# A change to a kernel

A Trainium2 kernel in Tile for eight cores. Each change is traced through the code before it is run; then its result is given, and at the end why.

## The inputs

From the reference program:

~~~python
kernel_name = 'mk_adj_ffn_d1_adj_256_592363'
~~~

The reference program's inputs, by name, type and shape, before any split over the cores:

~~~text
x: bfloat16 [2708, 256]
adj: bfloat16 [2708, 2708]
L0_gnn_gat_W: bfloat16 [3, 256, 256]
L0_gnn_gat_a: bfloat16 [3, 512, 1]
L0_gnn_edge_Wih: bfloat16 [768, 256]
L0_gnn_edge_Whh: bfloat16 [768, 256]
L0_gnn_edge_bih: bfloat16 [768]
L0_gnn_edge_bhh: bfloat16 [768]
L0_gnn_node_Wih: bfloat16 [768, 256]
L0_gnn_node_Whh: bfloat16 [768, 256]
L0_gnn_node_bih: bfloat16 [768]
L0_gnn_node_bhh: bfloat16 [768]
L0_ffn_Wr: bfloat16 [256, 8]
L0_ffn_br: bfloat16 [8]
L0_ffn_W1: bfloat16 [8, 256, 512]
L0_ffn_b1: bfloat16 [8, 512]
L0_ffn_W2: bfloat16 [8, 512, 256]
L0_ffn_b2: bfloat16 [8, 256]
L0_ffn_gamma: bfloat16 [256]
L0_ffn_beta: bfloat16 [256]
~~~

## The kernel

This version passes the check below.

~~~python
import contextlib
import ml_dtypes
import numpy as np
import concourse.bass as bass
from concourse import mybir
from concourse.alu_op_type import AluOpType as OP
from concourse.masks import make_identity
from concourse.mybir import ActivationFunctionType as AF
N, H, NH, F, E = 2708, 256, 3, 512, 8
R = 340
NB = 22
RT = [(0, 128), (128, 128), (256, 84)]
BIG = 1e30
GROUP = [list(range(8))]
f32, bf = mybir.dt.float32, mybir.dt.bfloat16
UNITS = [(t, i, 128, [(i, 128 * t, 0, 128)]) for t in range(2) for i in range(NH)]
UNITS += [(2, 3, 126, [(0, 256, 0, 84), (1, 256, 84, 42)]), (3, 4, 126, [(1, 298, 0, 42), (2, 256, 42, 84)])]
def cb(b):
    return 128 * b if b < 21 else N - 128
def input_shard_spec():
    return {}
def _consts():
    c = np.zeros((128, 5 * 128 + 168), np.float32)
    for u in UNITS:
        for i, r0, p0, n in u[3]:
            for row in (i, 6 + i):
                c[row, 128 * u[1] + p0 : 128 * u[1] + p0 + n] = 1.0
    for k, u in enumerate(UNITS[6:]):
        pat = c[:, 640 + 84 * k : 724 + 84 * k]
        pat[:] = 1.0
        for i, r0, p0, n in u[3]:
            for j in range(n):
                pat[p0 + j, r0 - 256 + j] = 0.0
    d = np.zeros((128, 128 + 7), np.float32)
    d[:, 0:128] = np.eye(128)
    for g in range(4):
        for i in range(3):
            for l in range(2):
                d[32 * g + 3 * l + i, 128 + i] = -1.0
                d[32 * g + 6 + 3 * l + i, 128 + 3 + i] = -1.0
        d[32 * g + 12, 128 + 6] = 1.0
    return c.astype(ml_dtypes.bfloat16), d
def kernel(tc, ins, outs):
    nc = tc.nc
    V, S, G, T, Y = nc.vector, nc.scalar, nc.gpsimd, nc.tensor, nc.sync
    x, adj, out = ins["x"], ins["adj"], outs[0]
    AXX = mybir.AxisListType.X
    pid = nc.partition_id()
    last = pid // 7
    def within(e, lo, hi):
        return nc.s_assert_within(e, lo, hi, skip_runtime_bounds_check_because="pid is below 8")
    start = [within(pid * R + 128 * t - last * 12, 0, N - RT[t][1]) for t in range(3)]
    start42 = within(pid * R + 298 - last * 12, 0, N - 42)
    lnst = [within(pid * 384 + 128 * t - last * (2688 + 128 * t - 2580), 0, N - 128) for t in range(3)]
    shift = within(12 - last * 12, 0, 12)
    cblob_d, cblobf_d = (nc.inline_tensor(c, name=f"cblob{k}") for k, c in enumerate(_consts()))
    with (
        contextlib.ExitStack() as stack,
        tc.sbuf_pool(name="w", bufs=1) as w,
        tc.sbuf_pool(name="ov", bufs=1) as ov,
        tc.sbuf_pool(name="tmp", bufs=2) as tmp,
        tc.psum_pool(name="ps", bufs=4) as ps,
        tc.psum_pool(name="pg", bufs=2) as pg,
        tc.psum_pool(name="pa", bufs=1) as pa,
    ):
        def bank(name, dt=f32):
            return ps.tile([128, 512 if dt == f32 else 1024], dt, name=name, tag="sc")
        ENG = mybir.EngineType
        stack.enter_context(tc.manual_schedule(engines={ENG.PE, ENG.Activation, ENG.DVE, ENG.Pool, ENG.SP}))
        X6 = w.tile([128, 6, H], bf, name="X6")
        G.memset(X6[:, 5, :], 0.0)
        gw = w.tile([128, NH, 2, H], bf, name="gw")
        S.dma_start(out=gw[:], in_=ins["L0_gnn_gat_W"][:, :, :].rearrange("i (h p) g -> p i h g", p=128))
        aq = w.tile([12, 128], bf, name="aq")
        S.dma_start(out=aq[:], in_=ins["L0_gnn_gat_a"][:, :, :].rearrange("i (q p) o -> (i q) (p o)", p=128))
        for t in range(3):
            Y.dma_start(out=X6[:, t, :], in_=x[bass.ds(lnst[t], 128), :])
        A_r = [w.tile([128, N], bf, name=f"A_r{t}") for t in range(3)]
        for t, (o, n) in enumerate(RT):
            Y.dma_start(out=A_r[t][0:n, :], in_=adj[bass.ds(start[t], n), :])
        cbl = w.tile([128, 808], bf, name="cbl")
        cblf = w.tile([128, 135], f32, name="cblf")
        Y.dma_start(out=cblf[:], in_=cblobf_d[:, :])
        Y.dma_start(out=cbl[:], in_=cblob_d[:, :])
        identf, comb = cblf[:, 0:128], cblf[:, 128:135]
        gsh = w.tile([96, 4, H], bf, name="gsh")
        for k, nm in enumerate(["edge_Wih", "edge_Whh", "node_Wih", "node_Whh"]):
            for g in range(3):
                Y.dma_start(out=gsh[32 * g : 32 * g + 32, k], in_=ins["L0_gnn_" + nm][bass.ds(within(pid * 32 + 256 * g, 0, 736), 32), :])
        for t, (o, n) in enumerate(RT):
            Y.dma_start(out=X6[0:n, 3 + t, :], in_=x[bass.ds(start[t], n), :])
        brow = w.tile([2, 2, 2, 512], bf, name="brow")
        for k in range(2):
            G.memset(brow[:, k, 1], 0.0)
        for k, g_ in enumerate(["edge", "node"]):
            bih, bhh = ins[f"L0_gnn_{g_}_bih"], ins[f"L0_gnn_{g_}_bhh"]
            for j, b_ in enumerate((bih, bhh)):
                Y.dma_start(out=brow[j : j + 1, k, 0, :], in_=b_[0:512].unsqueeze(0))
                Y.dma_start(out=brow[j : j + 1, k, 1, 256 * j : 256 * j + 256], in_=b_[512:768].unsqueeze(0))
        ident = w.tile([128, 128], bf, name="ident")
        make_identity(nc, ident[:])
        ones = w.tile([128, 128], bf, name="ones")
        G.memset(ones[:], 1.0)
        nhalf = w.tile([128, 4], f32, name="nhalf")
        G.memset(nhalf[:], -0.5)
        noti = w.tile([128, 128], bf, name="noti")
        V.tensor_scalar(out=noti[:], in0=ident[:], scalar1=-1.0, scalar2=1.0, op0=OP.mult, op1=OP.add)
        warm = w.tile([128, 1], f32, name="warm")
        S.activation(out=warm[:], in_=ones[:, 0:1], func=AF.Exp)
        zp = pg.tile([128, 512], f32, name="zp", tag="g")
        V.memset(zp[:], 0.0)
        esend = w.tile([12, 176 + 12 + R], f32, name="esend")
        vown = w.tile([128, 3, 26], bf, name="vown")
        dcol = w.tile([128, 3], f32, name="dcol")
        G.memset(vown[:, :, 12:13], 0.0)
        G.memset(vown[:, :, 25:26], 1.0)
        G.memset(dcol[:], 0.0)
        G.memset(esend[:], 0.0)
        mv = w.tile([128, 6, 2], f32, name="mv")
        rstd = w.tile([128, 6], f32, name="rstd")
        hh = w.tile([128, 6, H], bf, name="hh")
        def rsqrt(dst, src, p, k):
            G.tensor_scalar(out=dst, in0=src, scalar1=1e-5, scalar2=None, op0=OP.add)
            G.tensor_tensor(out=dst, in0=dst, in1=nhalf[0:p, 0:k], op=OP.pow)
        def layer_stats(src, mvs, rs, k):
            st6 = tmp.tile([128, k, 6], f32, name=f"st{k}")
            for t in range(k):
                V.bn_stats(out=st6[:, t], in_=src[:, t])
            for t in range(k):
                V.bn_aggr(out=mvs[:, t], in_=st6[:, t])
            rsqrt(rs, mvs[:, :, 1], 128, k)
        def norm_rows(t):
            V.tensor_scalar(out=hh[:, t], in0=X6[:, t], scalar1=mv[:, t, 0:1], scalar2=rstd[:, t : t + 1], op0=OP.subtract, op1=OP.mult)
        def gather(dst, src, pat):
            with tc.collective(replica_groups=GROUP, shared_outs=[dst], sems=1) as cc:
                inc = cc.remote_dma_broadcast_einops(dst, src, remote_sem=cc.sems[0], repeat=pat)
                cc.wait_inc(cc.sems[0], 16, acquire=[dst])
        A_T = w.tile([128, NB, R], bf, name="A_T")
        P_T = ov.tile([128, NB, R], bf, name="P_T", offset=0)
        M_T = ov.tile([128, NB, R], bf, name="M_T", offset=14976)
        dup = 128 - (N - 21 * 128)
        CH = ((0, 8), (8, 8), (16, 6))
        dj = w.tile([128, 128], bf, name="dj")
        def adj_diag(t):
            o, n = RT[t]
            dia = A_r[t][0:n, bass.ds(start[t], n)]
            V.tensor_tensor_reduce(out=dj[0:n, 0:n], in0=dia, in1=ident[0:n, 0:n], scale=1.0, scalar=0.0, op0=OP.mult, op1=OP.add, accum_out=dcol[0:n, t : t + 1])
            V.tensor_tensor(out=dia, in0=dia, in1=noti[0:n, 0:n], op=OP.mult)
        def adj_T(t, c):
            o, n = RT[t]
            b0, nb = CH[c]
            tp = bank("tpa", bf)
            tp3 = tp[:].rearrange("p (b c) -> p b c", b=8)
            for b in range(b0, b0 + nb):
                T.transpose(tp3[:, b - b0, 0:n], A_r[t][0:n, cb(b) : cb(b) + 128], ident[0:n, 0:n])
            dst = A_T[:, b0 : b0 + nb, o : o + n]
            (V.tensor_copy if c == 2 and t else S.copy)(dst, tp3[:, 0:nb, 0:n])
            if c == 2:
                G.memset(A_T[0:dup, 21, o : o + n], 0.0)
        def adj_masks(t, c, m_eng):
            o, n = RT[t]
            b0, nb = CH[c]
            src = A_T[:, b0 : b0 + nb, o : o + n]
            V.tensor_scalar(out=P_T[:, b0 : b0 + nb, o : o + n], in0=src, scalar1=0.0, scalar2=None, op0=OP.is_gt)
            m_eng.tensor_scalar(out=M_T[:, b0 : b0 + nb, o : o + n], in0=src, scalar1=0.0, scalar2=None, op0=OP.is_lt)
        def logits(cols, blocks=range(NB)):
            for m, Z_T in enumerate((P_T, M_T)):
                for b in blocks:
                    j = b % 4
                    T.matmul(zp[32 * j : 32 * j + 13, cols], lhsT=vb[:, b, 13 * m : 13 * m + 13], rhs=Z_T[:, b, cols], start=(m == 0 and b < 4), stop=(m == 1 and b + 4 >= NB), tile_position=(0, 32 * j))
        vall = w.tile([128, 8, 3, 26], bf, name="vall")
        hall = w.tile([128, 8, 3, H], bf, name="hall", tag="hall")
        vb = vall[:].rearrange("p s t k -> p (s t) k")
        hb = hall[:].rearrange("p s t k -> p (s t) k")
        L = ov.tile([12, 8, 182 + R], f32, name="L", offset=91264)
        if True:
            layer_stats(X6[:, 0:3], mv[:, 0:3], rstd[:, 0:3], 3)
            aqp = bank("aqp", bf)
            T.transpose(aqp[:, 0:12], aq[:], ident[0:12, 0:12])
            WT = ov.tile([128, NH, 2, 2, 128], bf, name="WT", offset=42240)
            wt_flat = WT[:].rearrange("p i a b c -> p (i a b c)")
            tpw = [bank(f"tpw{k}", bf) for k in range(2)]
            k = 0
            for i in range(NH):
                for a_ in range(2):
                    for b_ in range(2):
                        T.transpose(tpw[k // 6][:, 128 * (k % 6) : 128 * (k % 6) + 128], gw[:, i, b_, 128 * a_ : 128 * a_ + 128], ident[:])
                        k += 1
            aT = w.tile([128, 12], bf, name="aT")
            V.tensor_copy(aT[:], aqp[:, 0:12])
            S.copy(wt_flat[:, 0:768], tpw[0][:, 0:768])
            S.copy(wt_flat[:, 768:1536], tpw[1][:, 0:768])
            xtp = bank("xtp", bf)
            for t in range(3):
                for b_ in range(2):
                    T.transpose(xtp[:, 128 * (2 * t + b_) : 128 * (2 * t + b_) + 128], X6[:, t, 128 * b_ : 128 * b_ + 128], ident[:])
            xT = w.tile([128, 6, 128], bf, name="xT")
            S.copy(xT[:], xtp[:, 0:768].rearrange("p (k c) -> p k c", k=6))
            wap = bank("wap")
            for b_ in range(2):
                for i in range(NH):
                    for a_ in range(2):
                        T.matmul(wap[:, 6 * b_ + i : 6 * b_ + i + 4 : 3], lhsT=WT[:, i, a_, b_], rhs=aT[:, 4 * i + a_ : 4 * i + a_ + 3 : 2], start=(a_ == 0), stop=(a_ == 1))
            wahl = w.tile([128, 2, 12], bf, name="wahl")
            wap3 = wap[:, 0:12].rearrange("p (b k) -> p b k", b=2)
            V.tensor_copy(wahl[:, :, 0:6], wap3)
            V.tensor_tensor(out=wahl[:, :, 6:12], in0=wap3, in1=wahl[:, :, 0:6], op=OP.subtract)
            adj_diag(0)
            vp = bank("vp")
            for t in range(3):
                for b_ in range(2):
                    T.matmul(vp[:, 12 * t : 12 * t + 12], lhsT=xT[:, 2 * t + b_], rhs=wahl[:, b_], start=(b_ == 0), stop=(b_ == 1))
            for b_ in range(2):
                T.matmul(vp[:, 36:48], lhsT=ones[:], rhs=wahl[:, b_], start=(b_ == 0), stop=(b_ == 1))
            vp4 = vp[:, 0:48].rearrange("p (t h k) -> p t h k", t=4, h=2)
            vhi = w.tile([128, 4, 6], f32, name="vhi")
            V.tensor_copy(vhi[:], vp4[:, :, 0])
            vs4 = w.tile([128, 4, 6], f32, name="vs4")
            V.tensor_tensor(out=vs4[:], in0=vp4[:, :, 1], in1=vhi[:], op=OP.add)
            vf = w.tile([128, 3, 6], f32, name="vf")
            V.tensor_tensor(out=vf[:], in0=mv[:, 0:3, 0:1].broadcast_to([128, 3, 6]), in1=vs4[:, 3:4].broadcast_to([128, 3, 6]), op=OP.mult)
            V.tensor_tensor(out=vf[:], in0=vs4[:, 0:3], in1=vf[:], op=OP.subtract)
            V.tensor_tensor(out=vf[:], in0=vf[:], in1=rstd[:, 0:3].unsqueeze(2).broadcast_to([128, 3, 6]), op=OP.mult)
            vfp = vf[:].rearrange("p t (s i) -> p t s i", s=2)
            vo = vown[:, :, 0:12].rearrange("p t (s l i) -> p t s l i", s=2, l=2)
            V.tensor_copy(vo[:, :, :, 0], vfp)
            V.tensor_tensor(out=vo[:, :, :, 1], in0=vfp, in1=vo[:, :, :, 0], op=OP.subtract)
            V.tensor_copy(vown[:, :, 13:19], vown[:, :, 6:12])
            V.tensor_copy(vown[:, :, 19:25], vown[:, :, 0:6])
            hflat = hall[:].rearrange("p s t k -> p s (t k)")
            vflat = vall[:].rearrange("p s t k -> p s (t k)")
            adj_T(0, 0)
            adj_T(0, 1)
            adj_T(0, 2)
            for t in range(3):
                norm_rows(t)
            adj_diag(1)
            with tc.collective(replica_groups=GROUP, shared_outs=[vflat, hflat], sems=2) as cc:
                cc.remote_dma_broadcast_einops(vflat, vown[:].rearrange("p t k -> p (t k)"), remote_sem=cc.sems[0], repeat="R p f -> S p R f")
                cc.remote_dma_broadcast_einops(hflat, hh[:, 0:3].rearrange("p t k -> p (t k)"), remote_sem=cc.sems[1], repeat="R p f -> S p R f")
                cc.wait_inc(cc.sems[0], 16, acquire=[vflat])
                for c in range(3):
                    adj_masks(0, c, V)
                for c in range(3):
                    adj_T(1, c)
                adj_diag(2)
                for c in range(3):
                    adj_masks(1, c, V)
                for c in range(3):
                    adj_T(2, c)
                logits(slice(0, 256))
                for c in range(3):
                    adj_masks(2, c, V)
                logits(slice(256, R))
                cc.wait_inc(cc.sems[1], 16, acquire=[hflat])
            zs = w.tile([128, R], f32, name="zs")
            V.tensor_copy(zs[:], zp[:, 0:R])
            ez = bank("ez")
            ez3 = ez[:, 0:21].rearrange("p (t k) -> p t k", t=3)
            V.memset(ez[:, 14:21], 0.0)
            for t, (o, n) in enumerate(RT):
                T.matmul(ez3[0:n, t], lhsT=zs[:, o : o + n], rhs=comb, start=True, stop=True)
            nef = w.tile([128, 3, 6], f32, name="nef")
            z6 = w.tile([128, 3, 6], f32, name="z6")
            V.tensor_copy(z6[:], ez3[:, :, 0:6])
            V.scalar_tensor_tensor(out=nef[:], in0=z6[:], scalar=0.2, in1=z6[:], op0=OP.mult, op1=OP.min)
            ehl = w.tile([128, 3, 2, 6], bf, name="ehl")
            V.tensor_copy(ehl[:, :, 0], nef[:])
            V.tensor_tensor(out=ehl[:, :, 1], in0=nef[:], in1=ehl[:, :, 0], op=OP.subtract)
            etp, etf = bank("etp", bf), bank("etf")
            for t in range(3):
                T.transpose(etf[0:6, 128 * t : 128 * t + 128], nef[:, t], identf)
            for t in range(3):
                T.transpose(etp[0:12, 128 * t : 128 * t + 128], ehl[:, t].rearrange("p l i -> p (l i)"), ident[:])
            esf, esb = esend[0:6, 176:], esend[:, 0:176].bitcast(bf)
            V.tensor_copy(esf[:, bass.ds(shift, R)], etf[0:6, 0:R])
            V.tensor_copy(esb[:, bass.ds(shift, R)], etp[0:12, 0:R])
            gather(L[:], esend[:, 6:], "R p f -> S p R f")
        gT = ov.tile([128, 8, 4, 2, 3, 32], bf, name="gT", offset=78976)
        gTo = w.tile([128, 4, 2, 3, 32], bf, name="gTo")
        tpg = bank("tpg", bf)
        for k in range(4):
            for b_ in range(2):
                T.transpose(tpg[:, 96 * (2 * k + b_) : 96 * (2 * k + b_) + 96], gsh[:, k, 128 * b_ : 128 * b_ + 128], ident[0:96, 0:96])
        S.copy(gTo[:].rearrange("p k b g f -> p (k b g f)"), tpg[:, 0:768])
        gather(gT[:].rearrange("p s k b g f -> p s (k b g f)"), gTo[:].rearrange("p k b g f -> p (k b g f)"), "R p f -> S p R f")
        def gTv(k, b_, g0, g1):
            return gT[:, :, k, b_, g0:g1].rearrange("p s g f -> p g s f")
        hT = w.tile([128, 2, 3, 128], bf, name="hT")
        nsT = w.tile([128, 2, R], bf, name="nsT")
        def neighbour_sum(b_, evac):
            nsp = pa.tile([128, 512], f32, name=f"nsp{b_}", tag=["rz", "nn"][b_])
            for b in range(NB):
                T.matmul(nsp[:, 0:R], lhsT=hb[:, b, 128 * b_ : 128 * b_ + 128], rhs=A_T[:, b], start=(b == 0), stop=(b == NB - 1))
            evac(nsT[:, b_], nsp[:, 0:R])
        for t in range(2):
            V.tensor_scalar(out=A_r[t][:], in0=A_r[t][:], scalar1=0.0, scalar2=BIG, op0=OP.is_le, op1=OP.mult)
        layer_stats(X6[:, 3:6], mv[:, 3:6], rstd[:, 3:6], 3)
        Lf = L[0:6, :, 182:]
        ebs = [ov.tile([128, 8 * R], f32, name=f"eb{k}", offset=46336 + 10880 * k) for k in range(3)]
        Ld = tc.dram_tile([6, 8 * R], f32, name="Ld")
        Y.dma_start(out=Ld[:, :].rearrange("i (s c) -> i s c", s=8), in_=Lf)
        def e_load(s, dst):
            for i, r0, p0, m in next(u for u in UNITS if u[1] == s)[3]:
                Y.dma_start(out=dst[p0 : p0 + m], in_=Ld[i, :].partition_broadcast(m))
        def e_broadcast(s, dst):
            for k in range(8):
                eb = bank("eb")
                T.matmul(eb[:, 0:R], lhsT=cbl[0:12, 128 * s : 128 * s + 128], rhs=L[:, k, 0 : R // 2].bitcast(bf), start=True, stop=True)
                (V.tensor_copy if k % 2 and s == 0 else S.copy)(dst[:, R * k : R * k + R], eb[:, 0:R])
        e_load(2, ebs[2])
        Y.dma_start(out=A_r[2][84:126, :], in_=adj[bass.ds(start[2], 42), :])
        b1q = w.tile([32, 128], bf, name="b1q")
        Y.dma_start(out=b1q[:], in_=ins["L0_ffn_b1"][:, :].rearrange("e (q p) -> (e q) p", p=128))
        Wrb = w.tile([128, 2, E], bf, name="Wrb")
        Y.dma_start(out=Wrb[:], in_=ins["L0_ffn_Wr"][:, :].rearrange("(h p) e -> p h e", p=128))
        brb = w.tile([128, E], bf, name="brb")
        Y.dma_start(out=brb[:], in_=ins["L0_ffn_br"][:].partition_broadcast(128))
        gbb = w.tile([128, 2, H], bf, name="gbb")
        Y.dma_start(out=gbb[:, 0], in_=ins["L0_ffn_gamma"][:].partition_broadcast(128))
        Y.dma_start(out=gbb[:, 1], in_=ins["L0_ffn_beta"][:].partition_broadcast(128))
        rm_d = np.zeros((8, 128, 3), ml_dtypes.bfloat16)
        for r in range(8):
            for t, (o, n) in enumerate(RT):
                for p in range(n):
                    rm_d[r, p, t] = 0.0 if (r == 7 and o + p < 12) else 1.0
        rmt = nc.inline_tensor(rm_d, name="rowmask")
        rmf = w.tile([128, 3], bf, name="rmf")
        Y.dma_start(out=rmf[:], in_=rmt[bass.ds(pid, 1), :, :].squeeze(0))
        xe = w.tile([128, 3, H], f32, name="xe")
        x2 = ov.tile([128, 3, H], f32, name="x2", offset=96896)
        def gru_gates_h(k, t):
            o, n = RT[t]
            rz = pa.tile([128, 512], f32, name="rz", tag="rz")
            nn = pa.tile([128, 512], f32, name="nn", tag="nn")
            T.matmul(rz[0:n], lhsT=ones[0:2, 0:n], rhs=brow[:, k, 0], start=True, stop=False)
            T.matmul(nn[0:n], lhsT=ones[0:2, 0:n], rhs=brow[:, k, 1], start=True, stop=False)
            for b_ in range(2):
                T.matmul(rz[0:n], lhsT=hT[:, b_, t, 0:n], rhs=gTv(2 * k + 1, b_, 0, 2), start=False, stop=False)
                T.matmul(nn[0:n, 256:512], lhsT=hT[:, b_, t, 0:n], rhs=gTv(2 * k + 1, b_, 2, 3), start=False, stop=False)
            return rz, nn
        def gru_gates_x(k, t, inT, rz, nn):
            o, n = RT[t]
            for b_ in range(2):
                T.matmul(rz[0:n], lhsT=inT[:, b_, o : o + n], rhs=gTv(2 * k, b_, 0, 2), start=False, stop=(b_ == 1))
            for b_ in range(2):
                T.matmul(nn[0:n, 0:256], lhsT=inT[:, b_, o : o + n], rhs=gTv(2 * k, b_, 2, 3), start=False, stop=(b_ == 1))
        def gru_rz(k, t, rz):
            n = RT[t][1]
            th = tmp.tile([128, 512], bf, name="th")
            S.activation(out=th[0:n], in_=rz[0:n], func=AF.Tanh, scale=0.5)
            return th
        def gru_pre(k, t, th, nn):
            n = RT[t][1]
            u = tmp.tile([128, H], f32, name="u")
            V.scalar_tensor_tensor(out=u[0:n], in0=th[0:n, 0:256], scalar=1.0, in1=nn[0:n, 256:512], op0=OP.add, op1=OP.mult)
            V.scalar_tensor_tensor(out=u[0:n], in0=u[0:n], scalar=0.5, in1=nn[0:n, 0:256], op0=OP.mult, op1=OP.add)
            V.tensor_scalar(out=th[0:n, 256:512], in0=th[0:n, 256:512], scalar1=0.5, scalar2=0.5, op0=OP.mult, op1=OP.add)
            return u
        def gru_n(k, t, u):
            n = RT[t][1]
            nt = tmp.tile([128, H], bf, name="nt")
            S.activation(out=nt[0:n], in_=u[0:n], func=AF.Tanh)
            return nt
        def gru_mix(k, t, th, nt, eng):
            n = RT[t][1]
            dd = tmp.tile([128, H], bf, name="dd")
            eng.tensor_tensor(out=dd[0:n], in0=hh[0:n, 3 + t], in1=nt[0:n], op=OP.subtract)
            eng.tensor_tensor(out=dd[0:n], in0=dd[0:n], in1=th[0:n, 256:512], op=OP.mult)
            eng.tensor_tensor(out=dd[0:n], in0=dd[0:n], in1=nt[0:n], op=OP.add)
            return dd
        def gru_out(k, t, dd):
            n = RT[t][1]
            dst, base = ((xe, X6[0:n, 3 + t]), (x2, xe[0:n, t]))[k]
            V.scalar_tensor_tensor(out=dst[0:n, t], in0=dd[0:n], scalar=dcol[0:n, t : t + 1], in1=base, op0=OP.mult, op1=OP.add)
        class Cell:
            def __init__(self, k, t):
                self.k, self.t = k, t
            def gates_h(self):
                self.rz, self.nn = gru_gates_h(self.k, self.t)
            def gates_x(self):
                gru_gates_x(self.k, self.t, (nsT, esT)[self.k], self.rz, self.nn)
            def gates(self):
                self.gates_h()
                self.gates_x()
            def a1(self):
                self.th = gru_rz(self.k, self.t, self.rz)
            def d1(self):
                self.u = gru_pre(self.k, self.t, self.th, self.nn)
            def a2(self):
                self.nt = gru_n(self.k, self.t, self.u)
            def mix(self, eng=G):
                self.dd = gru_mix(self.k, self.t, self.th, self.nt, eng)
            def d2(self):
                gru_out(self.k, self.t, self.dd)
        mv2 = w.tile([128, 3, 2], f32, name="mv2")
        rs2 = w.tile([128, 3], f32, name="rs2")
        tf = xe
        tb = ov.tile([128, 3, H], bf, name="tb", offset=99968)
        tT = ov.tile([128, 2, 3, 128], bf, name="tT", offset=101504)
        rmb = w.tile([128, 3, 128], bf, name="rmb")
        def norm_stats(t):
            layer_stats(x2[:, t : t + 1], mv2[:, t : t + 1], rs2[:, t : t + 1], 1)
        def norm_apply(t, eng=G):
            V.tensor_scalar(out=tb[:, t], in0=x2[:, t], scalar1=mv2[:, t, 0:1], scalar2=rs2[:, t : t + 1], op0=OP.subtract, op1=OP.mult)
            eng.tensor_scalar(out=tf[:, t], in0=x2[:, t], scalar1=mv2[:, t, 0:1], scalar2=rs2[:, t : t + 1], op0=OP.subtract, op1=OP.mult)
        def norm_T(t):
            tp = bank("tpt", bf)
            for b_ in range(2):
                T.transpose(tp[:, 128 * b_ : 128 * b_ + 128], tb[:, t, 128 * b_ : 128 * b_ + 128], ident[:])
            S.copy(tT[:, :, t], tp[:, 0:256].rearrange("p (a c) -> p a c", a=2))
        GT = ov.tile([128, NH, 2, R], bf, name="GT", offset=104416)
        esT = ov.tile([128, 2, R], bf, name="esT", offset=103040)
        den = w.tile([128, 8], f32, name="den")
        iden = w.tile([128, 8], f32, name="iden")
        mcol = w.tile([128, 8], f32, name="mcol")
        scs = [ov.tile([128, N], f32, name=f"sc{k}", offset=10848 * k) for k in range(2)]
        Bts = [ov.tile([128, NB, 128], bf, name="Bt0", offset=21696), ov.tile([128, NB, 128], bf, name="Bt1", offset=91264)]
        ecs = [ov.tile([128, 6, 128], bf, name=f"ec{k}", offset=[27328, 42240][k]) for k in range(2)]
        def ttr(u, eb, k):
            at, s, n, parts = UNITS[u]
            V.tensor_tensor_reduce(out=scs[k % 2][0:n], in0=eb[0:n, 0:N], in1=A_r[at][0:n], scale=1.0, scalar=BIG / 10, op0=OP.add, op1=OP.min, accum_out=mcol[0:n, u : u + 1])
        def exps(u, k):
            n = UNITS[u][2]
            Et = tmp.tile([128, N], bf, name="Et")
            S.activation(out=Et[0:n], in_=scs[k % 2][0:n], func=AF.Exp, scale=-1.0, bias=mcol[0:n, u : u + 1], accum_out=den[0:n, u : u + 1])
            return Et
        def transposed(u, Et, k):
            at, s, n, parts = UNITS[u]
            tps = {}
            for c in (2, 0, 1):
                b0, nb = CH[c]
                tp = bank("tpe", bf)
                tp3 = tp[:].rearrange("p (b c) -> p b c", b=8)
                for b in range(b0, b0 + nb):
                    T.transpose(tp3[:, b - b0, 0:n], Et[0:n, cb(b) : cb(b) + 128], ident[0:n, 0:n])
                tps[c] = tp3
            return tps
        def weigh(u, tps, k, c, eng):
            at, s, n, parts = UNITS[u]
            b0, nb = CH[c]
            src = tps[c]
            if eng is G:
                S.copy(ecs[k % 2][:, 0:nb, 0:n], src[:, 0:nb, 0:n])
                src = ecs[k % 2]
            for i, r0, p0, m in parts:
                eng.tensor_tensor(out=Bts[k % 2][:, b0 : b0 + nb, p0 : p0 + m], in0=src[:, 0:nb, p0 : p0 + m], in1=A_T[:, b0 : b0 + nb, r0 : r0 + m], op=OP.mult)
        def inverse(u):
            n = UNITS[u][2]
            V.tensor_scalar(out=iden[0:n, u : u + 1], in0=den[0:n, u : u + 1], scalar1=1e-30, scalar2=None, op0=OP.max)
            V.reciprocal(iden[0:n, u : u + 1], iden[0:n, u : u + 1])
        def aggregate(u, k):
            n = UNITS[u][2]
            gp = pg.tile([128, H], f32, name="gp", tag="g")
            for b in range(NB):
                T.matmul(gp[0:n], lhsT=Bts[k % 2][:, b, 0:n], rhs=hb[:, b], start=(b == 0), stop=(b == NB - 1))
            return gp
        def normalise(u, gp):
            n = UNITS[u][2]
            gn = tmp.tile([128, H], bf, name="gn")
            S.activation(out=gn[0:n], in_=gp[0:n], func=AF.Copy, scale=iden[0:n, u : u + 1])
            return gn
        def flip(u, gn):
            at, s, n, parts = UNITS[u]
            gt = bank("gt", bf)
            for b_ in range(2):
                T.transpose(gt[:, 128 * b_ : 128 * b_ + n], gn[0:n, 128 * b_ : 128 * b_ + 128], ident[0:n, 0:n])
            gt3 = gt[:, 0:256].rearrange("p (a c) -> p a c", a=2)
            for i, r0, p0, m in parts:
                S.copy(GT[:, i, :, r0 : r0 + m], gt3[:, :, p0 : p0 + m])
        def edge_support(t):
            o, n = RT[t]
            ep = bank("ep")
            ep3 = ep[:, 0:256].rearrange("p (a c) -> p a c", a=2)
            for a_ in range(2):
                for i in range(NH):
                    for b_ in range(2):
                        T.matmul(ep3[:, a_, 0:n], lhsT=gw[:, i, b_, 128 * a_ : 128 * a_ + 128], rhs=GT[:, i, b_, o : o + n], start=(i + b_ == 0), stop=(i + b_ == 3))
            S.mul(esT[:, :, o : o + n], ep3[:, :, 0:n], 1.0 / NH)
        def mixed_mask(t):
            dia = A_r[t][0:126, bass.ds(start[2], 84)]
            k = t - 2
            V.tensor_tensor(out=dia, in0=dia, in1=cbl[0:126, 640 + 84 * k : 724 + 84 * k], op=OP.mult)
            V.tensor_scalar(out=A_r[t][0:126], in0=A_r[t][0:126], scalar1=0.0, scalar2=BIG, op0=OP.is_le, op1=OP.mult)
        def load_Y():
            A_Y = w.tile([128, N], bf, name="A_Y", tag="A_r0")
            Y.dma_start(out=A_Y[0:42, :], in_=adj[bass.ds(start42, 42), :])
            Y.dma_start(out=A_Y[42:126, :], in_=adj[bass.ds(start[2], 84), :])
            A_r.append(A_Y)
        def own_rows():
            tp = bank("tph", bf)
            for b_ in range(2):
                for t in range(3):
                    T.transpose(tp[:, 128 * (3 * b_ + t) : 128 * (3 * b_ + t) + 128], hh[:, 3 + t, 128 * b_ : 128 * b_ + 128], ident[:])
            S.copy(hT[:].rearrange("p a t c -> p (a t c)"), tp[:, 0:768])
        ce, cn = [Cell(0, t) for t in range(3)], [Cell(1, t) for t in range(3)]
        order = [(0, 0), (1, 1), (2, 2), (3, 0), (4, 1), (5, 2), (6, 0), (7, 1)]
        es = [lambda t=t: edge_support(t) for t in range(3)]
        pe = {0: [ce[0].gates], 1: [ce[1].gates], 2: [ce[2].gates], 4: [cn[0].gates], 7: [cn[1].gates]}
        act = {0: [ce[0].a1], 1: [ce[0].a2, ce[1].a1], 2: [ce[1].a2, ce[2].a1], 3: [ce[2].a2], 4: [cn[0].a1], 5: [cn[0].a2], 7: [cn[1].a1]}
        dve = {1: [ce[0].d1], 2: [ce[0].d2, ce[1].d1], 3: [ce[1].d2, ce[2].d1], 4: [ce[2].d2], 5: [cn[0].d1], 6: [cn[0].d2, lambda: norm_stats(0)], 7: [lambda: norm_apply(0)]}
        pool = {1: [ce[0].mix], 2: [ce[1].mix], 3: [ce[2].mix], 5: [cn[0].mix]}
        end = {3: [es[0]], 6: [es[1]], 7: [lambda: norm_T(0)]}
        def run(table, k):
            for f in table.get(k, []):
                f()
        def ttr_step(k):
            if k == 2:
                load_Y()
            if k == 4:
                e_load(3, ebs[0])
                mixed_mask(2)
            if k == 5:
                e_load(4, ebs[1])
            if k == 6:
                mixed_mask(3)
            ttr(order[k][0], ebs[order[k][1]], k)
        e_broadcast(0, ebs[0])
        neighbour_sum(0, S.copy)
        ttr_step(0)
        for t in range(3, 6):
            norm_rows(t)
        e_broadcast(1, ebs[1])
        Et = exps(0, 0)
        neighbour_sum(1, S.copy)
        ttr_step(1)
        own_rows()
        G.memset(x2[:, 2], 0.0)
        G.tensor_copy(rmb[:], rmf[:].unsqueeze(2).broadcast_to([128, 3, 128]))
        last = None
        for k, (u, _) in enumerate(order):
            tps = transposed(u, Et, k)
            if last:
                gn = normalise(last[0], last[1])
            weigh(u, tps, k, 2, G)
            if last:
                flip(last[0], gn)
            weigh(u, tps, k, 0, V)
            weigh(u, tps, k, 1, V)
            inverse(u)
            run(pe, k)
            if k < 7:
                Et = exps(order[k + 1][0], k + 1)
            if k < 6:
                ttr_step(k + 2)
            run(dve, k)
            run(act, k)
            run(pool, k)
            last = u, aggregate(u, k)
            run(end, k)
        gn = normalise(last[0], last[1])
        cn[1].d1()
        cn[1].a2()
        flip(last[0], gn)
        cn[2].gates_h()
        es[2]()
        cn[1].mix(V)
        cn[1].d2()
        norm_stats(1)
        cn[2].gates_x()
        cn[2].a1()
        norm_apply(1)
        norm_T(1)
        cn[2].d1()
        cn[2].a2()
        cn[2].mix(V)
        cn[2].d2()
        norm_stats(2)
        norm_apply(2)
        norm_T(2)
        W1 = ov.tile([128, E, 2, F], bf, name="W1", offset=29952)
        W2 = ov.tile([128, E, 4, H], bf, name="W2", offset=0)
        for e in range(E):
            Y.dma_start(out=W1[:, e], in_=ins["L0_ffn_W1"][e].rearrange("(h p) f -> p h f", p=128))
        for e in range(E):
            Y.dma_start(out=W2[:, e], in_=ins["L0_ffn_W2"][e].rearrange("(q p) d -> p q d", p=128))
        tpb = bank("tpb", bf)
        T.transpose(tpb[:, 0:32], b1q[:], ident[0:32, 0:32])
        b1T = w.tile([128, E, 4], f32, name="b1T")
        V.tensor_copy(b1T[:], tpb[:, 0:32].rearrange("p (e q) -> p e q", e=E))
        Wr = w.tile([128, 2, E], f32, name="Wr")
        V.tensor_copy(Wr[:], Wrb[:])
        late = ov.tile([128, 6144], bf, name="late", offset=58112)
        b2r = late[0:1, 4096:6144].rearrange("p (e d) -> p e d", e=E)
        Y.dma_start(out=b2r, in_=ins["L0_ffn_b2"][:, :].unsqueeze(0))
        csp = bank("csp")
        for b_ in range(2):
            for t in range(3):
                T.matmul(csp[:, 128 * b_ : 128 * b_ + 128], lhsT=tb[:, t, 128 * b_ : 128 * b_ + 128], rhs=rmb[:, t], start=(t == 0), stop=(t == 2))
        csb = ov.tile([128, 2, 128], f32, name="csb", offset=46336)
        V.tensor_copy(csb[:].rearrange("p a c -> p (a c)"), csp[:, 0:256])
        lgp = bank("lgp")
        for b_ in range(2):
            T.matmul(lgp[:, 0:E], lhsT=csb[:, b_], rhs=Wr[:, b_], start=(b_ == 0), stop=(b_ == 1))
        lgs = w.tile([128, E], f32, name="lgs")
        V.tensor_copy(lgs[:], lgp[:, 0:E])
        lga = w.tile([128, 8, E], f32, name="lga")
        gather(lga[:], lgs[:], "R p f -> S p R f")
        tTf = tT[:].rearrange("p a t c -> p a (t c)")
        rt = w.tile([128, 16, 8], f32, name="rt")
        V.tensor_reduce(out=rt[:, 0], in_=lga[:].rearrange("p s e -> p e s"), axis=AXX, op=OP.add)
        V.scalar_tensor_tensor(out=rt[:, 1], in0=rt[:, 0], scalar=1.0 / N, in1=brb[:], op0=OP.mult, op1=OP.add)
        def softmax8(dst, src, c):
            V.tensor_reduce(out=rt[:, 10, c : c + 1], in_=src, axis=AXX, op=OP.max, negate=True)
            S.activation(out=dst, in_=src, func=AF.Exp, bias=rt[:, 10, c : c + 1], accum_out=rt[:, 11, c : c + 1])
            V.reciprocal(rt[:, 12, c : c + 1], rt[:, 11, c : c + 1])
            V.tensor_scalar(out=dst, in0=dst, scalar1=rt[:, 12, c : c + 1], scalar2=None, op0=OP.mult)
        softmax8(rt[:, 2], rt[:, 1], 0)
        cap = float(np.ceil(N * 1.25 / E))
        V.tensor_scalar(out=rt[:, 3], in0=rt[:, 2], scalar1=float(N), scalar2=cap, op0=OP.mult, op1=OP.max)
        V.reciprocal(rt[:, 4], rt[:, 3])
        V.scalar_tensor_tensor(out=rt[:, 5], in0=rt[:, 4], scalar=cap, in1=rt[:, 2], op0=OP.mult, op1=OP.mult)
        softmax8(rt[:, 6], rt[:, 5], 1)
        S.activation(out=warm[:], in_=rt[:, 6, 0:1], func=AF.Gelu)
        V.max(rt[:, 7], rt[:, 6])
        ix = w.tile([128, 8], mybir.dt.uint32, name="ix")
        V.max_index(ix[:], rt[:, 7], rt[:, 6])
        wt = w.tile([128, 4], f32, name="wt")
        V.tensor_tensor(out=wt[:, 0:1], in0=rt[:, 7, 0:1], in1=rt[:, 7, 1:2], op=OP.subtract)
        S.activation(out=wt[:, 1:2], in_=wt[:, 0:1], func=AF.Tanh, scale=0.5)
        V.tensor_scalar(out=wt[:, 2:3], in0=wt[:, 1:2], scalar1=0.5, scalar2=0.5, op0=OP.mult, op1=OP.add)
        V.tensor_scalar(out=wt[:, 3:4], in0=wt[:, 1:2], scalar1=-0.5, scalar2=0.5, op0=OP.mult, op1=OP.add)
        W1s = late[:, 0:2048].rearrange("p (k h f) -> p k h f", k=2, h=2)
        W2s = late[:, 2048:4096].rearrange("p (k q d) -> p k q d", k=2, q=4)
        b1s = w.tile([128, 2, 4], f32, name="b1s")
        b2s = w.tile([1, 2, H], bf, name="b2s")
        for k in range(2):
            ev = V.value_load(ix[0:1, k : k + 1], min_val=0, max_val=E - 1)
            V.tensor_copy(W1s[:, k].unsqueeze(1), W1[:, bass.ds(ev, 1)])
            V.tensor_copy(b1s[:, k].unsqueeze(1), b1T[:, bass.ds(ev, 1)])
            V.tensor_scalar(out=W2s[:, k].unsqueeze(1), in0=W2[:, bass.ds(ev, 1)], scalar1=wt[:, 2 + k : 3 + k], scalar2=None, op0=OP.mult)
            V.tensor_scalar(out=b2s[:, k].unsqueeze(1), in0=b2r[:, bass.ds(ev, 1)], scalar1=wt[0:1, 2 + k : 3 + k], scalar2=None, op0=OP.mult)
        yps = [pa.tile([128, 512], f32, name="yp0", tag="rz"), pa.tile([128, 512], f32, name="yp1", tag="nn")]
        yp = [yps[0][:, 0:256], yps[1][:, 0:256], pg.tile([128, H], f32, name="yp2", tag="g")[:]]
        hid = ov.tile([128, 2, 4, 384], bf, name="hid", offset=47360)
        for t, (o, n) in enumerate(RT):
            for k in range(2):
                T.matmul(yp[t][0:n], lhsT=ones[0:1, 0:n], rhs=b2s[:, k], start=(k == 0), stop=False)
        for k in range(2):
            for q in range(4):
                hp = bank("hp")
                for b_ in range(2):
                    T.matmul(hp[:, 0:R], lhsT=W1s[:, k, b_, 128 * q : 128 * q + 128], rhs=tTf[:, b_, 0:R], start=(b_ == 0), stop=(b_ == 1))
                S.activation(out=hid[:, k, q, 0:R], in_=hp[:, 0:R], func=AF.Gelu, bias=b1s[:, k, q : q + 1])
                for t, (o, n) in enumerate(RT):
                    T.matmul(yp[t][0:n], lhsT=hid[:, k, q, o : o + n], rhs=W2s[:, k, q], start=False, stop=(k == 1 and q == 3))
        fin = ov.tile([128, 3, H], bf, name="fin", offset=53504)
        G.memset(fin[:, 2], 0.0)
        yt = ov.tile([128, 3, H], f32, name="yt", offset=55040)
        mv3 = w.tile([128, 3, 2], f32, name="mv3")
        rs3 = w.tile([128, 3], f32, name="rs3")
        for t, (o, n) in enumerate(RT):
            G.tensor_tensor(out=x2[0:n, t], in0=x2[0:n, t], in1=gbb[0:n, 1], op=OP.add)
        oall = w.tile([128, 8, 3, H], bf, name="oall", tag="hall")
        for t, (o, n) in enumerate(RT):
            V.tensor_tensor(out=yt[0:n, t], in0=yp[t][0:n], in1=tf[0:n, t], op=OP.add)
            st6 = tmp.tile([128, 6], f32, name="stn")
            V.bn_stats(out=st6[0:n], in_=yt[0:n, t])
            V.bn_aggr(out=mv3[0:n, t], in_=st6[0:n])
            rsqrt(rs3[0:n, t : t + 1], mv3[0:n, t, 1:2], n, 1)
            V.tensor_scalar(out=yt[0:n, t], in0=yt[0:n, t], scalar1=mv3[0:n, t, 0:1], scalar2=rs3[0:n, t : t + 1], op0=OP.subtract, op1=OP.mult)
            V.tensor_tensor(out=yt[0:n, t], in0=yt[0:n, t], in1=gbb[0:n, 0], op=OP.mult)
            V.tensor_tensor(out=fin[0:n, t], in0=yt[0:n, t], in1=x2[0:n, t], op=OP.add)
        gather(oall[:].rearrange("p s t k -> p s (t k)"), fin[:].rearrange("p t k -> p (t k)"), "R p f -> S p R f")
        body = out[0 : 7 * R, :].rearrange("(s r) d -> r s d", r=R)
        for t, (o, n) in enumerate(RT):
            Y.dma_start(out=body[o : o + n], in_=oall[0:n, 0:7, t])
            skip = 12 if t == 0 else 0
            base = N - R + o
            S.dma_start(out=out[base + skip : base + n, :], in_=oall[skip:n, 7, t])
~~~

## The check

Each version is built for the chip and then run in the instruction-level simulator with its race detector on. The run must end, and the outputs must be finite and agree with the reference within bounds. A version can fail by a data race, a semaphore race, a deadlock, NaN or inf, wrong values, a read of memory that it has not written, or a refusal by the build. The simulator fills memory that was never written with NaN and refuses most reads of bytes that still belong to an earlier tile. Tile gives a tile its slot at its first write; tiles of one tag take their slots in the order in which the code first writes them, while other ready work may be reordered; a deadlock over slots is found when the kernel is built. The race detector takes semaphore waits and drains, with what follows from them, as order. Queue order serves between TensorE's matmuls and transposes, except in the row-tile case below; on another engine it does not order a compute instruction's write after an earlier compute instruction's read, whatever the distance. It also counts as data races, when nothing orders them, two engines on one PSUM bank and 32-partition quadrant, reads included; two matmuls from different row tiles of one tiling mode into one bank and quadrant; and two Pool instructions in which different Q7 cores both read or both write the same 16 partitions, the cores being counted from each operand's start partition. A wait on an engine's compute instruction covers its earlier compute instructions. Most reads of SBUF or PSUM bytes last written under another tensor's name are refused, padding included.

## Change 1, to the kernel above

~~~diff
--- before.py
+++ after.py
@@ -288,11 +288,14 @@
             return gT[:, :, k, b_, g0:g1].rearrange("p s g f -> p g s f")
         hT = w.tile([128, 2, 3, 128], bf, name="hT")
         nsT = w.tile([128, 2, R], bf, name="nsT")
-        def neighbour_sum(b_, evac):
-            nsp = pa.tile([128, 512], f32, name=f"nsp{b_}", tag=["rz", "nn"][b_])
-            for b in range(NB):
-                T.matmul(nsp[:, 0:R], lhsT=hb[:, b, 128 * b_ : 128 * b_ + 128], rhs=A_T[:, b], start=(b == 0), stop=(b == NB - 1))
-            evac(nsT[:, b_], nsp[:, 0:R])
+        nsp = {}
+        def neighbour_sum(b_, blocks):
+            if b_ not in nsp:
+                nsp[b_] = pa.tile([128, 512], f32, name=f"nsp{b_}", tag=["rz", "nn"][b_])
+            for b in blocks:
+                T.matmul(nsp[b_][:, 0:R], lhsT=hb[:, b, 128 * b_ : 128 * b_ + 128], rhs=A_T[:, b], start=(b == 0), stop=(b == NB - 1))
+            if b == NB - 1:
+                S.copy(nsT[:, b_], nsp[b_][:, 0:R])
         for t in range(2):
             V.tensor_scalar(out=A_r[t][:], in0=A_r[t][:], scalar1=0.0, scalar2=BIG, op0=OP.is_le, op1=OP.mult)
         layer_stats(X6[:, 3:6], mv[:, 3:6], rstd[:, 3:6], 3)
@@ -303,12 +306,18 @@
         def e_load(s, dst):
             for i, r0, p0, m in next(u for u in UNITS if u[1] == s)[3]:
                 Y.dma_start(out=dst[p0 : p0 + m], in_=Ld[i, :].partition_broadcast(m))
-        def e_broadcast(s, dst):
-            for k in range(8):
+        def e_broadcast(s, dst, ks=range(8)):
+            for k in ks:
                 eb = bank("eb")
                 T.matmul(eb[:, 0:R], lhsT=cbl[0:12, 128 * s : 128 * s + 128], rhs=L[:, k, 0 : R // 2].bitcast(bf), start=True, stop=True)
                 (V.tensor_copy if k % 2 and s == 0 else S.copy)(dst[:, R * k : R * k + R], eb[:, 0:R])
         e_load(2, ebs[2])
+        W1 = ov.tile([128, E, 2, F], bf, name="W1", offset=29952)
+        W2 = [None, None]
+        def load_W2(j):
+            W2[j] = ov.tile([128, E, 2, H], bf, name=f"W2{j}", offset=[68096, 0][j])
+            for q in range(2):
+                Y.dma_start(out=W2[j][:, :, q], in_=ins["L0_ffn_W2"][:, 256 * j + 128 * q : 256 * j + 128 * q + 128].rearrange("e p d -> p e d"))
         Y.dma_start(out=A_r[2][84:126, :], in_=adj[bass.ds(start[2], 42), :])
         b1q = w.tile([32, 128], bf, name="b1q")
         Y.dma_start(out=b1q[:], in_=ins["L0_ffn_b1"][:, :].rearrange("e (q p) -> (e q) p", p=128))
@@ -327,6 +336,8 @@
         rmt = nc.inline_tensor(rm_d, name="rowmask")
         rmf = w.tile([128, 3], bf, name="rmf")
         Y.dma_start(out=rmf[:], in_=rmt[bass.ds(pid, 1), :, :].squeeze(0))
+        for b_ in range(2):
+            Y.dma_start(out=W1[:, :, b_], in_=ins["L0_ffn_W1"][:, 128 * b_ : 128 * b_ + 128].rearrange("e p f -> p e f"))
         xe = w.tile([128, 3, H], f32, name="xe")
         x2 = ov.tile([128, 3, H], f32, name="x2", offset=96896)
         def gru_gates_h(k, t):
@@ -416,7 +427,7 @@
         mcol = w.tile([128, 8], f32, name="mcol")
         scs = [ov.tile([128, N], f32, name=f"sc{k}", offset=10848 * k) for k in range(2)]
         Bts = [ov.tile([128, NB, 128], bf, name="Bt0", offset=21696), ov.tile([128, NB, 128], bf, name="Bt1", offset=91264)]
-        ecs = [ov.tile([128, 6, 128], bf, name=f"ec{k}", offset=[27328, 42240][k]) for k in range(2)]
+        ecs = [ov.tile([128, 6, 128], bf, name="ec0", offset=27328), w.tile([128, 6, 128], bf, name="ec1")]
         def ttr(u, eb, k):
             at, s, n, parts = UNITS[u]
             V.tensor_tensor_reduce(out=scs[k % 2][0:n], in0=eb[0:n, 0:N], in1=A_r[at][0:n], scale=1.0, scalar=BIG / 10, op0=OP.add, op1=OP.min, accum_out=mcol[0:n, u : u + 1])
@@ -496,10 +507,11 @@
         ce, cn = [Cell(0, t) for t in range(3)], [Cell(1, t) for t in range(3)]
         order = [(0, 0), (1, 1), (2, 2), (3, 0), (4, 1), (5, 2), (6, 0), (7, 1)]
         es = [lambda t=t: edge_support(t) for t in range(3)]
-        pe = {0: [ce[0].gates], 1: [ce[1].gates], 2: [ce[2].gates], 4: [cn[0].gates], 7: [cn[1].gates]}
-        act = {0: [ce[0].a1], 1: [ce[0].a2, ce[1].a1], 2: [ce[1].a2, ce[2].a1], 3: [ce[2].a2], 4: [cn[0].a1], 5: [cn[0].a2], 7: [cn[1].a1]}
-        dve = {1: [ce[0].d1], 2: [ce[0].d2, ce[1].d1], 3: [ce[1].d2, ce[2].d1], 4: [ce[2].d2], 5: [cn[0].d1], 6: [cn[0].d2, lambda: norm_stats(0)], 7: [lambda: norm_apply(0)]}
-        pool = {1: [ce[0].mix], 2: [ce[1].mix], 3: [ce[2].mix], 5: [cn[0].mix]}
+        pe = {0: [lambda: neighbour_sum(1, range(NB))], 1: [ce[0].gates], 2: [ce[1].gates], 3: [ce[2].gates], 4: [cn[0].gates], 7: [cn[1].gates]}
+        top = {2: [ce[0].d1], 3: [ce[0].d2, ce[1].d1], 4: [ce[1].d2, ce[2].d1], 5: [ce[2].d2, cn[0].d1], 6: [cn[0].d2, lambda: norm_stats(0)], 7: [lambda: norm_apply(0)]}
+        act = {2: [ce[0].a2], 3: [ce[1].a2], 4: [ce[2].a2], 5: [cn[0].a2]}
+        pool = {2: [ce[0].mix], 3: [ce[1].mix], 4: [ce[2].mix], 5: [cn[0].mix]}
+        post = {1: [ce[0].a1], 2: [ce[1].a1], 3: [ce[2].a1], 4: [cn[0].a1], 7: [cn[1].a1]}
         end = {3: [es[0]], 6: [es[1]], 7: [lambda: norm_T(0)]}
         def run(table, k):
             for f in table.get(k, []):
@@ -516,37 +528,44 @@
                 mixed_mask(3)
             ttr(order[k][0], ebs[order[k][1]], k)
         e_broadcast(0, ebs[0])
-        neighbour_sum(0, S.copy)
+        e_broadcast(1, ebs[1], range(0, 4))
+        neighbour_sum(0, range(0, 11))
+        e_broadcast(1, ebs[1], range(4, 8))
         ttr_step(0)
+        Et = exps(0, 0)
         for t in range(3, 6):
             norm_rows(t)
-        e_broadcast(1, ebs[1])
-        Et = exps(0, 0)
-        neighbour_sum(1, S.copy)
+        neighbour_sum(0, range(11, NB))
         ttr_step(1)
-        own_rows()
         G.memset(x2[:, 2], 0.0)
         G.tensor_copy(rmb[:], rmf[:].unsqueeze(2).broadcast_to([128, 3, 128]))
         last = None
         for k, (u, _) in enumerate(order):
+            run(top, k)
             tps = transposed(u, Et, k)
             if last:
                 gn = normalise(last[0], last[1])
             weigh(u, tps, k, 2, G)
+            run(act, k)
+            run(pool, k)
             if last:
                 flip(last[0], gn)
             weigh(u, tps, k, 0, V)
             weigh(u, tps, k, 1, V)
             inverse(u)
+            if k == 0:
+                own_rows()
             run(pe, k)
             if k < 7:
                 Et = exps(order[k + 1][0], k + 1)
             if k < 6:
                 ttr_step(k + 2)
-            run(dve, k)
-            run(act, k)
-            run(pool, k)
+            if k == 4:
+                load_W2(0)
+            if k == 6:
+                load_W2(1)
             last = u, aggregate(u, k)
+            run(post, k)
             run(end, k)
         gn = normalise(last[0], last[1])
         cn[1].d1()
@@ -568,20 +587,15 @@
         norm_stats(2)
         norm_apply(2)
         norm_T(2)
-        W1 = ov.tile([128, E, 2, F], bf, name="W1", offset=29952)
-        W2 = ov.tile([128, E, 4, H], bf, name="W2", offset=0)
-        for e in range(E):
-            Y.dma_start(out=W1[:, e], in_=ins["L0_ffn_W1"][e].rearrange("(h p) f -> p h f", p=128))
-        for e in range(E):
-            Y.dma_start(out=W2[:, e], in_=ins["L0_ffn_W2"][e].rearrange("(q p) d -> p q d", p=128))
         tpb = bank("tpb", bf)
         T.transpose(tpb[:, 0:32], b1q[:], ident[0:32, 0:32])
         b1T = w.tile([128, E, 4], f32, name="b1T")
         V.tensor_copy(b1T[:], tpb[:, 0:32].rearrange("p (e q) -> p e q", e=E))
         Wr = w.tile([128, 2, E], f32, name="Wr")
         V.tensor_copy(Wr[:], Wrb[:])
-        late = ov.tile([128, 6144], bf, name="late", offset=58112)
-        b2r = late[0:1, 4096:6144].rearrange("p (e d) -> p e d", e=E)
+        late = ov.tile([128, 4096], bf, name="late", offset=58112)
+        b2t = ov.tile([1, E * H], bf, name="b2t", offset=8192)
+        b2r = b2t[:].rearrange("p (e d) -> p e d", e=E)
         Y.dma_start(out=b2r, in_=ins["L0_ffn_b2"][:, :].unsqueeze(0))
         csp = bank("csp")
         for b_ in range(2):
@@ -628,7 +642,8 @@
             ev = V.value_load(ix[0:1, k : k + 1], min_val=0, max_val=E - 1)
             V.tensor_copy(W1s[:, k].unsqueeze(1), W1[:, bass.ds(ev, 1)])
             V.tensor_copy(b1s[:, k].unsqueeze(1), b1T[:, bass.ds(ev, 1)])
-            V.tensor_scalar(out=W2s[:, k].unsqueeze(1), in0=W2[:, bass.ds(ev, 1)], scalar1=wt[:, 2 + k : 3 + k], scalar2=None, op0=OP.mult)
+            for j in range(2):
+                V.tensor_scalar(out=W2s[:, k, 2 * j : 2 * j + 2].unsqueeze(1), in0=W2[j][:, bass.ds(ev, 1)], scalar1=wt[:, 2 + k : 3 + k], scalar2=None, op0=OP.mult)
             V.tensor_scalar(out=b2s[:, k].unsqueeze(1), in0=b2r[:, bass.ds(ev, 1)], scalar1=wt[0:1, 2 + k : 3 + k], scalar2=None, op0=OP.mult)
         yps = [pa.tile([128, 512], f32, name="yp0", tag="rz"), pa.tile([128, 512], f32, name="yp1", tag="nn")]
         yp = [yps[0][:, 0:256], yps[1][:, 0:256], pg.tile([128, H], f32, name="yp2", tag="g")[:]]
~~~

### Trace

1. Hunks in order.
 - `neighbour_sum` takes a block range and keeps `nsp[b_]` (tags rz, nn) across calls.
 - `e_broadcast` takes `ks`.
 - `W1` is allocated and loaded early at ov 29952, by two DMAs. `W2` becomes two tiles at 68096 and 0.
 - `ec1` moves from ov 42240 into pool w.
 - The tables become `pe`, `top`, `act`, `pool`, `post`. `own_rows` moves into trip 0, and `load_W2` is called at k==4 and k==6.
 - `late` shrinks to 4096 elements, and `b2t` is new at 8192.
 - `W2s` is filled in two halves.

2. The ov map in bytes.
 - P_T 0–14960, M_T 14976–29936, WT 42240–45312.
 - ebs 46336–57216, 57216–68096, 68096–78976. gT 78976–91264, L 91264–107968.
 - scs 0–10832 and 10848–21680. Bt0 21696–27328, ec0 27328–28864, Bt1 91264–96896.
 - W1 takes 8·2·512·2 = 16384 bytes, 29952–46336. Its only earlier neighbour in that range is WT, last read by the `wap` matmuls long before. The old ec1 at 42240 would have collided with a live W1, and the diff moves it to w.

3. Is `W2[0]` put over a live tile? It covers 68096–76288, inside ebs[2]. ebs[2] is read by `ttr` for order entries 2 and 5. `ttr_step(5)` is called in trip 3, and `load_W2(0)` comes in trip 4 after `ttr_step(6)`, which uses ebs[0]. The last reader precedes it in the code, so the DMA waits for that release.

4. `W2[1]` covers 0–8192, inside scs[0]. scs[0] serves even steps. Step 6 is written by `ttr_step(6)` in trip 4 and read by `exps` in trip 5. `load_W2(1)` comes in trip 6, where `exps` of step 7 reads scs[1]. Clear.

5. `b2t` covers 8192–12288, over both scs tiles, and its DMA is issued after the loop, past every `exps`. `late` is now 58112–66304, ending below `W2[0]` at 68096; it used to reach 70400, so the shrink is needed. Its slices `0:2048` and `2048:4096` fit in 4096, and b2r no longer uses it. csb, hid, fin and yt tile 46336–58112, over ebs[0] and a little of ebs[1], both dead by then. No overlap among live tiles is left.

6. Space. With 32-byte rounding, w adds up as follows, in groups:
 - X6 to A_r 22720; through brow 31040; through rstd 34304.
 - Through A_T 52352; through hall 66144; through gTo 71264.
 - Through xe 78624; through rs3 81728; plus ec1 1536 gives 83264.
 
 tmp is 2·(96+32+1024+1024+512+512+5440+512+32) = 18368, and ov is 108512. The total is 210144 against about 208 KiB, which leaves about 2,700. It fits, though narrowly.

7. Indices.
 - `W1[:, :, b_]` is [128,8,512], and the source `[:, 128*b_ : 128*b_+128]` rearranged to "p e f" is [128,8,512], the same rows as h in the old load.
 - `W2[j][:, :, q]` holds rows 256j+128q, and `W2s[:, k, 2*j : 2*j+2]` receives q = 2j and 2j+1, so block numbering matches the old q. Both sides of that `tensor_scalar` are [128,1,2,256].
 - `b2r` is [1,8,256], as before.

8. Does splitting the sum break accumulation? First call, b = 0..10: start only at b=0, and b ends at 10, so no copy. Second call, b = 11..21: no start, stop at 21, then `S.copy`. Between them the PE runs `eb` matmuls with start=True. By the PSUM page of the Trainium skill, first_mm clears bits of its own 2 KiB bank only, and eb lies in the ps pool while nsp0 holds the rz bank. The partial sum survives. `neighbour_sum(1, range(NB))` in trip 0 does the nn bank in one go.

9. Are nsT and hT ready for the first gates? `own_rows` and `neighbour_sum(1)` are in trip 0, and `ce[0].gates` is in trip 1. The rz and nn tiles of Cell 0 wait for the two `S.copy` reads. On ACT, trip 0 runs ec copy, hT copy, nsT[1] copy, exps(1), none of which waits on trip 1. hh rows 3..5 come from `norm_rows`, before `ttr_step(1)` on V.

10. Cells by hand.
 - ce0: gates 1, a1 post 1, d1 top 2, a2 act 2, mix pool 2, d2 top 3.
 - ce1 and ce2 follow one trip later each.
 - cn0: gates 4, a1 post 4, d1 top 5, a2 act 5, mix pool 5, d2 top 6.
 - cn1: gates 7, a1 post 7, then the tail.
 
 Each new rz follows the prior a1, and each new nn follows the prior d1: ce1.gates in trip 2 comes after d1 at that trip's top, and cn0.gates in trip 4 after ce2.d1 at top 4. For esT, es[0] ends trip 3, after flip(2); es[1] ends trip 6, after flip(5). Both precede their users.

11. Can the queues lock? In trip 3, V begins with ce0.d2, which waits for Pool mix0 of trip 2. That waits for ACT a2 of trip 2, which waits for V d1 at top 2 and the ec copy of `transposed(2)`. All are earlier in code. tmp tiles with two buffers: th2 at post 3 needs th0, last read by mix0 in trip 2; dd for cn0 in trip 5 needs dd1, read at top 4. Closed.

12. The sc tag has four banks. Trip 0 uses three tpe and one tph. Trip 1's three tpe and its gt take the four banks that the ACT copy, the V weighs and the hT copy of trip 0 free. In trip 3, ep takes the bank released by the c=2 ec copy; trip 4 then needs banks freed by V weighs and the flip copy. No bank waits on a later instruction.

13. SP queue: W1 loads, load_Y (waits ttr 2), e_load(3) (waits ttr 3), e_load(4) (waits ttr 4), W2[0] (waits ttr 5), W2[1] (waits exps 6). ttr 6 and 7 need only the e_loads ahead of the blocked entries. No cycle. Pool gains no operand with a new start partition, so the Q7 rule is untouched. ec1 is written `0:nb, 0:n` and read in the same range, under its own name.

14. No fault was found. The riskiest access is the W2[1] load over scs[0], closed by `exps(order[k + 1][0], k + 1)` in trip 5 preceding `if k == 6`. The remaining doubt is the narrow SBUF margin of step 6. The version is expected to pass.

Verdict before the run: it passes the check (chance of passing: 82 in 100).

### Result

The version passed the check.

## Why change 1 passed

A near version deadlocked:

~~~text
concourse.bass_interp.DeadlockException: Deadlock detected!
Tile ec1_583 (needed by I-784, InstTensorCopy from kernel.py::455) is waiting for a slot of tag 'offset=42240 bytes=1536 bufs=1 align_bytes=32' of pool 'ov' (bufs=1); live tiles on the bytes of that tag's free slots: W1_549.
If tiles on the same bytes must be live at the same time, give one of them other bytes, for example with offset= or a larger ring window.
Core 0, ins I-785, InstTensorTensor from kernel.py::458 deadlocked waiting for instruction I-784, InstTensorCopy from kernel.py::455 to complete in instruction I-785
[cut]
~~~

From that version to this one:

~~~diff
--- before.py
+++ after.py
@@ -317,6 +317,6 @@
         def load_W2(j):
             W2[j] = ov.tile([128, E, 2, H], bf, name=f"W2{j}", offset=[68096, 0][j])
-            for e in range(0, E, 2):
-                Y.dma_start(out=W2[j][:, e : e + 2], in_=ins["L0_ffn_W2"][e : e + 2, 256 * j : 256 * j + 256].rearrange("e (q p) d -> p e q d", p=128))
+            for q in range(2):
+                Y.dma_start(out=W2[j][:, :, q], in_=ins["L0_ffn_W2"][:, 256 * j + 128 * q : 256 * j + 128 * q + 128].rearrange("e p d -> p e d"))
         Y.dma_start(out=A_r[2][84:126, :], in_=adj[bass.ds(start[2], 42), :])
         b1q = w.tile([32, 128], bf, name="b1q")
@@ -337,6 +337,6 @@
         rmf = w.tile([128, 3], bf, name="rmf")
         Y.dma_start(out=rmf[:], in_=rmt[bass.ds(pid, 1), :, :].squeeze(0))
-        for e in range(0, E, 2):
-            Y.dma_start(out=W1[:, e : e + 2], in_=ins["L0_ffn_W1"][e : e + 2].rearrange("e (h p) f -> p e h f", p=128))
+        for b_ in range(2):
+            Y.dma_start(out=W1[:, :, b_], in_=ins["L0_ffn_W1"][:, 128 * b_ : 128 * b_ + 128].rearrange("e p f -> p e f"))
         xe = w.tile([128, 3, H], f32, name="xe")
         x2 = ov.tile([128, 3, H], f32, name="x2", offset=96896)
@@ -428,5 +428,5 @@
         scs = [ov.tile([128, N], f32, name=f"sc{k}", offset=10848 * k) for k in range(2)]
         Bts = [ov.tile([128, NB, 128], bf, name="Bt0", offset=21696), ov.tile([128, NB, 128], bf, name="Bt1", offset=91264)]
-        ecs = [ov.tile([128, 6, 128], bf, name=f"ec{k}", offset=[27328, 42240][k]) for k in range(2)]
+        ecs = [ov.tile([128, 6, 128], bf, name="ec0", offset=27328), w.tile([128, 6, 128], bf, name="ec1")]
         def ttr(u, eb, k):
             at, s, n, parts = UNITS[u]
~~~

The easiest place to break was `ec1`. Change 1 loads `W1` before the unit loop, on ov bytes 29952 to 46336 (8·2·512·2 = 16384). W1 stays live until `V.tensor_copy(W1s[:, k].unsqueeze(1), W1[:, bass.ds(ev, 1)])`, far behind the loop.

The near version kept `ec1` on bytes 42240 to 43776, inside W1. Its message says this directly: `ec1_583` waits for a slot at `offset=42240 bytes=1536`, and the live tile is `W1_549`. I-784, an `InstTensorCopy` that fits `S.copy(ecs[k % 2]...)`, cannot be placed. I-785, an `InstTensorTensor`, waits for it. W1's last reader needs the results of that loop, so W1 cannot be released first.

The line that prevents this is `w.tile([128, 6, 128], bf, name="ec1")`: pool w gives ec1 bytes of its own. The reshaped W1 and W2 loads in the same diff keep the tiles and offsets, so they do not bear on the cycle.

In the kernel before the change ec1 also stood at 42240, but `W1 = ov.tile(...)` came after the loop, so W1 waited for ec1.

The rule comes from the check text and the message: a tile gets its slot at its first write, and tiles on the same bytes cannot be live together. The build found the cycle, so no program reached a chip.

The trace in hindsight. Step 2 decided it: "The old ec1 at 42240 would have collided with a live W1, and the diff moves it to w."

Step 6, "through rstd 34304": recounted, the group from ident to rstd is 3232 bytes, giving 34272. So w is 83232, not 83264, the total 210112, and the spare still about 2,700.

Step 13, "ttr 6 and 7 need only the e_loads": ttr 6 also reads rows 84 to 126 of `A_r[2]`, and ttr 7 reads `A_Y` from `load_Y`. Those DMAs too stand ahead of the W2 loads, so no cycle follows.

The pass settles the SBUF margin and the slot order.

To carry over. When a load is moved ahead of a loop into a pool with fixed offsets, list every tile first written between the new load and the loaded tile's last read, and check that none shares any byte with the loaded tile.
